# A change to a kernel

A Trainium2 kernel in raw Bass. Each change is traced through the code before it is run; then its result is given, and at the end why.

## The inputs

From the reference program:

~~~python
kernel_name = 'mk_seq_postln_d2_jaxref_r4_d88a14'
~~~

The reference program's inputs, by name, type and shape:

~~~text
L0_attn_x: float32 [4, 2048, 256]
L0_attn_Wq: float32 [256, 256]
L0_attn_bq: float32 [256]
L0_attn_Wk: float32 [256, 256]
L0_attn_bk: float32 [256]
L0_attn_Wv: float32 [256, 256]
L0_attn_bv: float32 [256]
L0_attn_Wo: float32 [256, 256]
L0_attn_bo: float32 [256]
L0_attn_orf: float32 [64, 16]
L0_ffn_w_gate: float32 [704, 256]
L0_ffn_w_up: float32 [704, 256]
L0_ffn_w_down: float32 [256, 704]
L1_attn_wq: float32 [256, 256]
L1_attn_wk_a: float32 [64, 256]
L1_attn_wk_b: float32 [256, 64]
L1_attn_wv_a: float32 [64, 256]
L1_attn_wv_b: float32 [256, 64]
L1_attn_wo: float32 [256, 256]
L1_ffn_w_router: float32 [256, 8]
L1_ffn_wi: float32 [8, 256, 1024]
L1_ffn_wo: float32 [8, 1024, 256]
~~~

## The kernel

This version passes the check below. Parts that the changes do not touch are left out, as marked.

~~~python
from collections import Counter
from contextlib import ExitStack
from itertools import chain
import numpy as np
import concourse.bass as bass
from concourse import mybir
F32 = mybir.dt.float32
BF16 = mybir.dt.bfloat16
I32 = mybir.dt.int32
U32 = mybir.dt.uint32
ALU = mybir.AluOpType
ACT = mybir.ActivationFunctionType
AX = mybir.AxisListType.X
P = 128
NT = 64
D = 256
# ... lines 17 to 29 left out
def keys_order(b):
# ... lines 31 to 33 left out
    for C in range(4 * b, 4 * b + 4):
# ... lines 35 to 42 left out
    yield [("kv", 16 * b + 14)]
    yield [("kv", 16 * b + 15), ("kvs", b)]
    yield [("kvt", b)]
def queries_order(b, chunks, way):
    stats = None
    for c in chunks:
# ... lines 49 to 59 stand in the diff
        stats = C
    yield []
    yield [("ap0", C)]
def beside_queries(plan, b, keys, weights):
    behind = {"q": (0, 2), "nq": (2,), "pq": (0, 1, 0, 1), "num": (0, 2), "o": (0, 1)}
    for units in queries_order(b, range(4), 0):
        plan += units + next(weights, [])
        for name, C in (u[:2] for u in units if u[0] in behind):
# ... lines 68 to 173 left out
def make_plan():
    plan, prepared, ready, rows, bg = [], set(), set(), set(), []
# ... lines 176 to 209 left out
        units = next(mx, None)
        if units:
            plan.extend(units)
            rows.update(u[1:] for u in units if u[0] == "R2")
# ... lines 214 to 219 stand in the diff
        beside_queries(plan, b, k, w)
        together(plan, k)
        if b == 1:
            together(plan, w)
            plan.extend(("rl", C) for C in range(8, CH))
    together(plan, queries_order(3, (0, 2), 0), queries_order(3, (1, 3), 1), chain(inputs_order(0), inputs_order(1)))
    plan.append(("phase1",))
# ... lines 227 to 234 left out
    for T in range(-1, NT + 7):
# ... lines 236 to 259 left out
        if T in (6, 8, 10, 12):
# ... lines 261 to 325 left out
        for stages in (("ob", "oc"), ("od",), ("oe",), ("og",)):
# ... lines 327 to 348 left out
        self.eng, self.seen = eng, {}
    def wait_ge(self, sem, value):
        if self.seen.get(sem.name, 0) < value:
            self.eng.wait_ge(sem, value)
            self.seen[sem.name] = value
A_STAGES = ("S", "R1", "pt", "pa", "px", "pp", "pv")
D_STAGES = ("M", "fo", "r6", "r8", "im")
def program(nc, t, ctx):
    plan = make_plan()
    at, a_no, d_no = {}, {}, {}
    before = {s: {} for s in ("num", "o", "wt")}
# ... lines 360 to 362 left out
        at[step] = times[step[0]]
# ... lines 364 to 369 left out
    def sem(name):
        return ctx.enter_context(nc.semaphore(name))
# ... lines 372 to 374 left out
    bank = lambda i, n=1: ps[:, 512 * i:512 * (i + n)]
# ... lines 376 to 407 left out
    WT = {n: take(f"W{n}T", [P, 2, 256]) for n in "qkvo"}
    bqk = {n: take(f"b{n}", [P, 2]) for n in "qk"}
    bvo = {n: take(f"b{n}", [P, 256]) for n in "vo"}
    Wblk = take("Wblk", [P, 512])
    n8 = take("n8", [P, 8])
    nq = take("nq", [P, 2, 96])
# ... lines 414 to 421 left out
    va = [take(f"va{i}", [P, 4, 16, 32]) for i in range(2)]
    ns = [take(f"ns{i}", [P, 4, 16]) for i in range(2)]
    phi = [take(f"phi{i}", [P, 1024]) for i in range(3)]
    phq = [take(f"phq{i}", [P, 4, 512]) for i in range(2)]
    rB = take("rB", [P, 512])
# ... lines 427 to 429 left out
    aT = [take(f"aT{i}", [P, 2, 512]) for i in range(2)]
# ... lines 431 to 554 left out
    for e, o in enumerate((0, 8192, 24576, stack_at, 4096, 12288, 16384, 28672)):
        top[0] = o
        wi.append(take(f"wi_e{e}", [P, 2, 1024]))
        wo.append(take(f"wo_e{e}", [P, 8, 256]))
    eo = [dram(f"eo{g}", (SLOTS + 1, D)) for g in range(2)]
    x1d = dram("x1d", (8192, D))
    x2d = dram("x2d", (8192, D))
    qd = dram("qd", (4, 6, 256, 2048), BF16)
    kd = dram("kd", (4, 6, 256, 2048), BF16)
    vdr = dram("vdr", (4, 16, 4, P, P))
    rd = dram("rd", (4, 512))
    (pe_k, pe_v, pe_kn, pe_phi, pe_kv, pe_kvt, pe_q, pe_nq, pe_pq, pe_den, pe_num, pe_o, pe_wt, pe_tt, pe_up,
     pe_dn, pe_fold, pe_A, pe_D, pe_V, pe_xt, pe_eu, pe_ed) = (sem(n) for n in (
# ... lines 568 to 580 stand in the diff
     pool_ps, pool_R2, pool_at) = (sem(n) for n in (
        "pool_setup", "pool_res", "pool_k2", "pool_phi", "pool_q", "pool_pq", "pool_eps",
        "pool_eps1", "pool_rstd", "pool_shift", "dve_wr", "pool_qx", "pool_ps", "pool_R2", "pool_at"))
    (ld_ident, ld_k, ld_v, ld_n, ld_orf, ld_q, ld_o, ld_selq, ld_w, ld_l1, ld_l2, ld_xc, ld_eb, ld_route, ld_rows, ld_at, ld_pk, ld_den) = (
        sem(n) for n in ("ld_ident", "ld_k", "ld_v", "ld_n", "ld_orf", "ld_q", "ld_o", "ld_selq", "ld_w", "ld_l1",
                         "ld_l2", "ld_xc", "ld_eb", "ld_route", "ld_rows", "ld_at", "ld_pk", "ld_den"))
    st_clear, st_x1, st_x2, st_parts, st_rd = (sem(n) for n in ("st_clear", "st_x1", "st_x2", "st_parts", "st_rd"))
    ld_x = [sem(f"ld_x{i}") for i in range(8)]
    ld_xk, ld_xq, ld_qk, ld_gp = (
        [sem(f"{n}{i}") for i in range(2)]
        for n in ("ld_xk", "ld_xq", "ld_qk", "ld_gp"))
    st_vst = [sem(f"st_vst{i}") for i in range(3)]
    ld_qm = [sem(f"ld_qm{i}") for i in range(4)]
    ld_we = [sem(f"ld_we{i}") for i in range(8)]
    ld_gx, st_of, st_fin, pool_of, dve_iv, pe_yt, act_yt = (
        sem(n) for n in ("ld_gx", "st_of", "st_fin", "pool_of", "dve_iv", "pe_yt", "act_yt"))
    st_er = [sem(f"st_er{i}") for i in range(6)]
# ... lines 598 to 617 left out
    v_bank = lambda C, g: bank(5 + g if C < 4 else 0)
    def tensor_program(eng):
        w = Once(eng)
        def mm(out, a, b, start=True, stop=True, skip=False):
            return eng.matmul(out, a, b, start=start, stop=stop, skip_group_check=skip)
        def tr(out, a, n=P):
            return eng.transpose(out, a, ident[0:n, 0:n])
        def k(C, ht):
# ... lines 626 to 628 left out
            if C < 4:
                if ht and C:
                    w.wait_ge(act_kn, at["kn", C - 1])
# ... lines 632 to 635 left out
            elif C % 4:
                w.wait_ge(act_kn, at["kn", C - 1])
            else:
                w.wait_ge(dve_kvt, C // 4)
            mm(o, WT["k"][:, 0, ht * P:(ht + 1) * P], xk[i][:, 0, :], True, False)
# ... lines 641 to 652 stand in the diff
                for k in range(2):
                    d = mm(v_bank(C, g)[:, 256 * j:256 * j + 256], xk[i][:, k, (2 * g + j) * P:(2 * g + j + 1) * P], WT["v"][:, k, :], k == 0, k == 1)
            d.then_inc(pe_v, 1)
        def kn(C):
# ... lines 657 to 663 stand in the diff
            d.then_inc(pe_kn, 1)
        def phi_(n):
            C, j = divmod(n, 4)
            w.wait_ge(act_k, at["k", C, 1])
            w.wait_ge(dve_setup, 4)
            if n:
                w.wait_ge(dve_phi, n)
            for ht in range(2):
                d = mm(bank(1 + ht), kT[C % 2][:, ht, j * P:(j + 1) * P], Wblk)
            d.then_inc(pe_phi, 1)
# ... lines 674 to 680 stand in the diff
            for G in range(4):
                for k in range(4):
                    h = 8 * (G // 2) + 2 * k + G % 2
# ... lines 684 to 689 stand in the diff
            w.wait_ge(act_kn, at["kn", 4 * b + 3])
            tr(bank(0)[:, 0:P], kvS[:, 0:P])
            tr(bank(0)[:, P:2 * P], kvS[:, P:2 * P]).then_inc(pe_kvt, 1)
        def wt(m, a):
            w.wait_ge(dve_wr, 3 * (m + 1))
# ... lines 695 to 700 stand in the diff
                if m == 2:
                    d = tr(bank(7)[0:n, kt * P:(kt + 1) * P], wxn[:, kt * 704 + a * P:kt * 704 + a * P + n])
                else:
                    d = tr(bank(7)[:, kt * P:kt * P + n], wxn[0:n, a * 256 + kt * P:a * 256 + (kt + 1) * P], n)
            d.then_inc(pe_wt, 1)
        def q(C, ht):
            i, b4 = C % 2, way_of(C)["banks"][0]
# ... lines 708 to 711 left out
            elif former(C) is not None:
                w.wait_ge(dve_o, at["o", former(C), 1])
            elif C:
                w.wait_ge(dve_kvt, 4)
# ... lines 716 to 718 left out
            mm(bank(b4), WT["q"][:, 1, ht * P:(ht + 1) * P], xq_[i][:, 1, :], False, True).then_inc(pe_q, 1)
        def nq_(C):
            b4 = way_of(C)["banks"][0]
# ... lines 722 to 724 left out
            mm(bank(b4)[0:96, :], nq[:, 0, :], way_of(C)["q2"][:, 0, :], True, False)
            mm(bank(b4)[0:96, :], nq[:, 1, :], way_of(C)["q2"][:, 1, :], False, True).then_inc(pe_nq, 1)
        def pq(C, ht, g):
            i, (b4, b5, b7) = C % 2, way_of(C)["banks"]
# ... lines 729 to 735 stand in the diff
                w.wait_ge(act_pq, at["pq", former(C), 1, 1])
            else:
                w.wait_ge(dve_phi, 64 if C else 0)
            for k in range(2):
                p = 2 * g + k
                mm(bank(b5 + k), Wblk[:, P * p:P * p + P], qT[i][:, ht, :], True, False)
            w.wait_ge(dve_nq, 3 * at["nq", C])
            w.wait_ge(pool_setup, 6)
            for k in range(2):
                d = mm(bank(b5 + k), selq[0:96, 4 * ht + 2 * g + k, :], way_of(C)["stk"][0:96, :], False, True)
            d.then_inc(pe_pq, 1)
        def num(C, ht):
            b4, b5, b7 = way_of(C)["banks"]
            phq = way_of(C)["phq"]
            V, Dn = kvV[C // 4 % 2], kvD[C // 4 % 2]
            w.wait_ge(pool_pq, at["pq", C, ht, 1])
            w.wait_ge(dve_kvt, C // 4 + 1)
            if ht:
                w.wait_ge(dve_rec, at["num", C, 0])
            elif former(C) is not None:
                w.wait_ge(dve_o, at["o", former(C), 0])
            else:
# ... lines 758 to 768 stand in the diff
                d = mm(bank(b4)[32 * k:32 * k + 32, :], V[:, 4 * ht + k, :], phq[ht][:, k, :])
            d.then_inc(pe_num, 1)
# ... lines 771 to 778 stand in the diff
                for k in range(2):
                    T = 2 * g + j
                    d = mm(bank(bb)[:, 256 * j:256 * j + 256], aT[C % 2][:, k, T * P:(T + 1) * P], WT["o"][:, k, :], k == 0, k == 1)
            d.then_inc(pe_o, 1)
        def phase1():
            w.wait_ge(dve_o, 32)
            w.wait_ge(act_wt, 18)
        def fold(i):
# ... lines 787 to 791 left out
            elif i == 1:
                w.wait_ge(act_fold, 1)
                for o in range(2):
                    d = mm(bank(6)[0:64, P * o:P * o + P], wkb[:, o, :], rot[:, o, :])
            elif i == 2:
                w.wait_ge(ld_l2, 64)
                w.wait_ge(dve_vst, 4)
                w.wait_ge(act_fold, 2)
# ... lines 800 to 854 left out
        def for_act(*step):
            w.wait_ge(act_A, max(0, a_no[step] - (1 if beside_ffn(step) else 3)))
# ... lines 857 to 860 left out
        def pt(b, c, k):
# ... lines 862 to 864 left out
            else:
                w.wait_ge(act_norm, c + 1)
                w.wait_ge(act_fold, 3)
# ... lines 868 to 872 left out
        def pa(b, c):
            w.wait_ge(act_A, a_of("pt", b, c, 1))
# ... lines 875 to 877 left out
            mm(o, wkaT[:, 1, :], x2T[:, 1, :], False, True).then_inc(pe_A, 1)
        def px(b, c):
            w.wait_ge(act_A, a_of("pt", b, c, 1))
# ... lines 881 to 886 left out
        def pp(b, c, qk, ht):
            w.wait_ge(act_fold, 2)
# ... lines 889 to 892 left out
            else:
                w.wait_ge(act_A, a_of("pa", b, c))
                d = mm(o, wkR[0:64, ht * P:(ht + 1) * P], lat[0:64, :])
            d.then_inc(pe_A, 1)
        def pv(b, c, j):
            w.wait_ge(act_A, a_of("pa", b, c))
            o = for_act("pv", b, c, j)
            mm(o[:, 0:256], lat[64:128, j * P:(j + 1) * P], wvb[64:128, :]).then_inc(pe_A, 1)
# ... lines 901 to 912 left out
        def S(n, st, i):
# ... lines 914 to 918 left out
            mm(o, KS[0:98, s, kt * P:(kt + 1) * P], QS[0:98, s, qc * 512:(qc + 1) * 512]).then_inc(pe_A, 1)
        def V(n, st):
            x = at["V", n, st]
            qc, kt = divmod(st, 16)
            w.wait_ge(act_A, a_of("S", n, st, 3))
            if kt == 0 and at["c1", n, qc] > 1:
                w.wait_ge(act_Ob, at["c1", n, qc] - 1)
# ... lines 926 to 928 left out
        def fo(T):
            b, q4 = T // 16, T // 4 % 4
            w.wait_ge(ld_at, 64 * at["og", 4 * b + 3, q4])
            w.wait_ge(act_fold, 3)
# ... lines 933 to 936 left out
        def r6(g):
# ... lines 938 to 940 left out
            mm(o, trib[:, P:2 * P], M.rearrange("p a b c -> p (a b c)")).then_inc(pe_D, 1)
        def r8(g):
            o = for_dve("r8", g)
            mm(o, trib[:, 0:P], M.rearrange("p a b c -> p (a b c)")).then_inc(pe_D, 1)
        def phase3():
            w.wait_ge(act_Ob, 64)
            w.wait_ge(act_A, a_no["phase3",])
# ... lines 948 to 954 left out
        def xt(g, b):
            w.wait_ge(ld_gx, 160 * (g + 1))
            if at["xt", g, b] > 1:
                w.wait_ge(act_xt, at["xt", g, b] - 1)
# ... lines 959 to 961 left out
        def eu(g, e, n):
            i, fs, x = e % 2, ((0, 1, 2), (3, 4, 5), (6, 7))[n], at["eu", g, e, n]
            w.wait_ge(act_xt, at["xt", g, (160 * e + 159) // P])
            w.wait_ge(ld_we[e], 32)
            if x > 3:
                w.wait_ge(act_eu, x - 3)
# ... lines 968 to 973 left out
        def ed(g, e):
            w.wait_ge(act_eu, at["eu", g, e, 2])
            if at["ed", g, e] > 1:
                w.wait_ge(act_ed, at["ed", g, e] - 1)
            for k in range(2):
                for f in range(8):
                    d = mm(bank(4)[:, 160 * k:160 * k + 160], wo[e][:, f, k * P:(k + 1) * P], h3[e % 2][:, f, :], f == 0, f == 7)
            d.then_inc(pe_ed, 1)
        def yt(g, b):
            x = 10 * g + b
            w.wait_ge(act_ed, 8 * g + (P * b + P - 1) // 160 + 1)
            w.wait_ge(act_yt, x)
            c = P * (b % 5)
# ... lines 987 to 993 stand in the diff
        for step in plan:
            if step[0] in stages:
                stages[step[0]](*step[1:])
    def scalar_program(eng):
        w = Once(eng)
        def copy(out, a):
            return eng.activation(out, a, ACT.Copy, bias=0.0, scale=1.0)
        def k(C, ht):
            w.wait_ge(pe_k, at["k", C, ht])
            w.wait_ge(ld_k, 32)
# ... lines 1004 to 1009 stand in the diff
                w.wait_ge(dve_phi, 4 * (C - 1))
            copy(flat(ns[C % 2]), k_bank(C, 1)[:, 0:64]).then_inc(act_kn, 1)
        def phi_(n):
            w.wait_ge(dve_phi, n + 1)
            eng.activation(phi[n % 3], phi[n % 3], ACT.Exp, bias=0.0, scale=1.0).then_inc(act_phi, 1)
        def kvs(b):
            w.wait_ge(pe_kv, 16 * (b + 1))
            w.wait_ge(pe_kvt, b)
            copy(kvS, bank(3)[:, 0:256]).then_inc(act_kvs, 1)
        def magnitude(c, xn):
            return eng.activation(c, xn, ACT.Abs, bias=0.0, scale=RAISE)
        def wa(m):
# ... lines 1022 to 1024 left out
        def xa(G):
# ... lines 1026 to 1028 left out
        def ha(p):
            w.wait_ge(dve_qh, QH * p + 5)
            magnitude(hc, hn[p % 2]).then_inc(act_ha, 1)
        def wt(m, a):
            w.wait_ge(pe_wt, at["wt", m, a])
# ... lines 1034 to 1039 left out
        def q(C, ht):
            b4 = way_of(C)["banks"][0]
            w.wait_ge(pe_q, at["q", C, ht])
            w.wait_ge(ld_q, 32)
            if C > 1:
                w.wait_ge(pe_num, at["num", C - 2, 1])
            eng.activation(qT[C % 2][:, ht, :], bank(b4), ACT.Identity, bias=bqk["q"][:, ht:ht + 1], scale=1.0).then_inc(act_q, 1)
        def nq_(C):
            b4 = way_of(C)["banks"][0]
            w.wait_ge(pe_nq, at["nq", C])
            if former(C) is not None:
                w.wait_ge(pe_num, at["num", former(C), 1])
            else:
                w.wait_ge(pe_kv, 64 if C else 0)
            copy(way_of(C)["stk"][0:96, :], bank(b4)[0:96, :]).then_inc(act_nq, 1)
        def pq(C, ht, g):
            b5 = way_of(C)["banks"][1]
            w.wait_ge(pe_pq, at["pq", C, ht, g])
            if former(C) is not None:
                w.wait_ge(pe_num, at["num", former(C), ht])
            elif C:
                w.wait_ge(pe_kv, 64)
# ... lines 1062 to 1064 left out
        def fold(i):
            w.wait_ge(pe_fold, i + 1)
            if i == 0:
                copy(flat(wqR), bank(6)).then_inc(act_fold, 1)
            elif i == 1:
                copy(wkR[0:64, :], bank(6)[0:64, 0:256]).then_inc(act_fold, 1)
            elif i == 3:
                copy(wo1[:, :, 256:264], bank(6)[:, 0:16].rearrange("p (a b) -> p a b", a=2)).then_inc(act_fold, 1)
# ... lines 1073 to 1109 left out
        def pt(b, c, k):
# ... lines 1111 to 1113 left out
            copy(x2T[:, k, :], o).then_inc(act_A, 1)
        def pa(b, c):
# ... lines 1116 to 1118 left out
            copy(lat, o).then_inc(act_A, 1)
        def px(b, c):
            o = from_pe("px", b, c)
            T0 = 16 * b + 4 * c
            copy(L[:, T0:T0 + 4, :].rearrange("p a b -> p (a b)"), o[:, 0:32]).then_inc(act_A, 1)
        def pp(b, c, qk, ht):
            w.wait_ge(pool_ps, 4 * (at["ps", b, c, qk] - 1))
            o = from_pe("pp", b, c, qk, ht)
            copy(pres[:, ht, :], o).then_inc(act_A, 1)
        def pv(b, c, j):
# ... lines 1129 to 1132 left out
            copy(vst[i][:, :, 0:16], o[:, 0:256].rearrange("p (a b) -> p a b", a=16)).then_inc(act_A, 1)
        def R1(n, qc):
            w.wait_ge(ld_rows, 128 * (at["R1", n, qc] - 1))
            o = from_pe("R1", n, qc)
            copy(mres[0:16, :], o[0:16, 0:P]).then_inc(act_A, 1)
        def S(n, st, i):
# ... lines 1139 to 1142 left out
            eng.activation(Pb[(u - 1) % 9], o, ACT.Exp, bias=0.0, scale=0.25).then_inc(act_A, 1)
        def c1(n, qc):
# ... lines 1145 to 1147 left out
            copy(Ob, bank(3)).then_inc(act_Ob, 1)
        def r2(g):
            w.wait_ge(dve_r1, g + 1)
            eng.activation(pr, tmp, ACT.Exp, bias=0.0, scale=1.0).then_inc(act_r2, 1)
        def xt(g, b):
# ... lines 1153 to 1160 left out
            copy(xT[:, :, c:c + P], bank(0)[:, 0:256].rearrange("p (k t) -> p k t", k=2)).then_inc(act_xt, 1)
        def eu(g, e, n):
# ... lines 1163 to 1166 left out
            eng.activation(flat(h3[i][:, fs[0]:fs[1], :]), bank(1 + (x - 1) % 3)[:, 0:160 * (fs[1] - fs[0])], ACT.Relu,
                           bias=0.0, scale=1.0).then_inc(act_eu, 1)
        def ed(g, e):
# ... lines 1170 to 1174 left out
            copy(yT[:, :, c:c + 160], bank(4)[:, 0:320].rearrange("p (k t) -> p k t", k=2)).then_inc(act_ed, 1)
        def yt(g, b):
            x = 10 * g + b
            w.wait_ge(pe_yt, x + 1)
            if x > 5:
# ... lines 1180 to 1186 stand in the diff
        for step in plan:
            if step[0] in stages:
                stages[step[0]](*step[1:])
    def vector_program(eng):
# ... lines 1191 to 1193 left out
        def quant(x, n, sc, rs, xn, own, made):
            eng.tensor_reduce(rs, blk(x), AX, ALU.max, apply_absolute_value=True).then_inc(own, 1)
            w.wait_ge(own, made + 1)
            eng.tensor_scalar(sc, rs, 1.0 / 6.0, 1e-12, ALU.mult, ALU.max).then_inc(own, 1)
            w.wait_ge(own, made + 2)
            eng.reciprocal(rs, sc).then_inc(own, 1)
            w.wait_ge(own, made + 3)
            eng.tensor_scalar(rs, rs, -(1.0 - 2.0 ** -24), None, ALU.mult).then_inc(own, 1)
            w.wait_ge(own, made + 4)
            eng.tensor_tensor(blk(xn), blk(x), wide(rs, n // 16, 16), ALU.mult).then_inc(own, 1)
        def norm_stats(x, step, tiles=4):
# ... lines 1205 to 1208 left out
            d.then_inc(dve_bn, 1)
            w.wait_ge(dve_bn, n)
            for j in range(tiles):
                d = eng.bn_aggr(mv[:, i, j, :], stat[:, i % 4, j, :])
            d.then_inc(dve_ag, 1)
        def norm_apply(x, of, tiles=4):
# ... lines 1215 to 1218 left out
            d.then_inc(dve_norm, 1)
        def setup():
            eng.memset(Wblk, 0.0).then_inc(dve_setup, 1)
            for v in va:
                eng.memset(v, 1.0).then_inc(dve_setup, 1)
            w.wait_ge(ld_orf, 128)
            eng.tensor_scalar(Wblk, Wblk, 0.5, None, ALU.mult).then_inc(dve_setup, 1)
            eng.memset(W[:, 1280:1536], 0.0).then_inc(dve_setup, 1)
        def wq(m):
# ... lines 1228 to 1230 left out
        def wb(m, i):
            w.wait_ge(act_wq, m + 1)
            w.wait_ge(dve_wr, 3 * m + i)
            if i == 0:
                d = eng.scalar_tensor_tensor(out=wxn, in0=wc, scalar=LEAST, in1=wxn, op0=ALU.max, op1=ALU.add)
            elif i == 1:
                d = eng.scalar_tensor_tensor(out=wxn, in0=wc, scalar=LEAST, in1=wxn, op0=ALU.max, op1=ALU.subtract)
# ... lines 1238 to 1253 stand in the diff
            w.wait_ge(act_kn, C + 1)
            if n > 2:
                w.wait_ge(pe_kv, n - 2)
            eng.tensor_tensor(phi[n % 3].rearrange("p (a b) -> p a b", a=16), bank(1, 2).rearrange("p (a b) -> p a b", a=16),
                              wide(ns[C % 2][:, j, :], 16, 64), ALU.add).then_inc(dve_phi, 1)
        def kvt(b):
            w.wait_ge(pe_kvt, b + 1)
            w.wait_ge(pool_setup, 5)
            if b > 1:
                w.wait_ge(pe_num, at["num", 4 * b - 5, 1])
            V, Dn = kvV[b % 2], kvD[b % 2]
            kv = bank(0)[:, 0:256].rearrange("p (a b) -> p a b", a=8)
# ... lines 1266 to 1268 left out
            eng.tensor_copy(Dn[64:128, :, 16:32], kv[64:128, :, 16:32]).then_inc(dve_kvt, 1)
        def nq_(C):
            f, b4, x = way_of(C), way_of(C)["banks"][0], 3 * at["nq", C]
            stk, m2, sr = f["stk"], f["m2"], f["sr"]
            w.wait_ge(act_nq, at["nq", C])
            if C == 13:
                w.wait_ge(pe_kv, 64)
            eng.tensor_tensor(sr[0:96, :], bank(b4)[0:96, :], stk[0:96, :], ALU.subtract).then_inc(dve_nq, 1)
            w.wait_ge(dve_nq, x - 2)
            eng.tensor_copy(stk[32:64, :], sr[32:64, :])
            eng.tensor_copy(m2[64:96, :], sr[64:96, :]).then_inc(dve_nq, 1)
            w.wait_ge(dve_nq, x - 1)
            eng.tensor_tensor(stk[64:96, :], sr[64:96, :], m2[64:96, :], ALU.subtract).then_inc(dve_nq, 1)
        def num(C, ht):
# ... lines 1283 to 1295 stand in the diff
            w.wait_ge(pool_res, C + 1)
            x = X[:, 4 * C + 2 * g:4 * C + 2 * g + 2, :]
            eng.tensor_tensor(x, bank(bb).rearrange("p (a b) -> p a b", a=2), x, ALU.add).then_inc(dve_o, 1)
        def st0(C):
            w.wait_ge(dve_o, at["o", C, 1])
            norm_stats(X[:, 4 * C:4 * C + 4, :], ("st0", C))
        def ap0(C):
            norm_apply(X[:, 4 * C:4 * C + 4, :], ("st0", C))
        def fold(i):
            if i == 0:
                w.wait_ge(pe_o, 32)
                for v in vst:
                    eng.memset(v, 1.0).then_inc(dve_vst, 1)
                eng.memset(lat[:, 0:P], 1.0 / D).then_inc(dve_vst, 1)
# ... lines 1310 to 1313 left out
        def qx(G):
            i = G % 2
            w.wait_ge(dve_norm, norm_at["ap0", G])
            if G < 2:
                w.wait_ge(pe_v, 32)
# ... lines 1319 to 1325 left out
        def up(T):
# ... lines 1327 to 1331 left out
            eng.tensor_tensor(hh[p % 2][:, 704 * b:704 * b + 704].rearrange("p (a b) -> p a b", a=2),
                              bank(2, 2).rearrange("p (a b) -> p a b", a=2)[:, :, 0:352],
                              sg[b].rearrange("p (a b) -> p a b", a=2), ALU.mult).then_inc(dve_up, 1)
# ... lines 1335 to 1341 left out
        def qb(p):
# ... lines 1343 to 1345 left out
            eng.scalar_tensor_tensor(out=hn[i], in0=hc, scalar=LEAST, in1=hn[i], op0=ALU.max, op1=ALU.add).then_inc(dve_qh, 1)
        def qc(p):
# ... lines 1348 to 1351 left out
            eng.tensor_tensor(blk(hn[i]), blk(hn[i]), wide(hs[i][0], 88, 16), ALU.mult).then_inc(dve_rh, 1)
        def da(T):
            w.wait_ge(pe_dn, T + 1)
            eng.tensor_tensor(X[:, T, :], bank(7)[:, 0:256], X[:, T, :], ALU.add).then_inc(dve_da, 1)
# ... lines 1356 to 1375 left out
        def ob(n, qc):
            x = at["ob", n, qc]
            w.wait_ge(ld_pk, 16 * x)
            eng.reciprocal(pk, pk).then_inc(dve_den, 1)
        def fo(T):
            w.wait_ge(ld_eb, 16 * (T // 4 + 1))
            o = from_pe("fo", T)
            w.wait_ge(act_A, a_of("px", T // 16, T // 4 % 4))
            eng.tensor_tensor(eb[:, T % 4, :], o[:, 0:256], eb[:, T % 4, :], ALU.add)
            eng.tensor_tensor(L[:, T, :], o[:, 256:264], L[:, T, :], ALU.add).then_inc(dve_D, 1)
# ... lines 1386 to 1443 left out
        def r8(g):
            o = from_pe("r8", g)
            w.wait_ge(dve_route, made[0])
            eng.tensor_tensor(pos, o, inc, ALU.add).then_inc(dve_D, 1)
# ... lines 1448 to 1477 left out
        def iv(g, j):
# ... lines 1479 to 1483 left out
            eng.tensor_tensor(mvt[j % 2], Bk[:, ks, :].unsqueeze(2).to_broadcast([P, 8, 5, 10]),
                              K5.rearrange("p k t c -> p (k t) c")[:, ks, :].unsqueeze(3).to_broadcast([P, 8, 5, 10]), ALU.mult).then_inc(dve_iv, 1)
        def im(g, j):
            o = from_pe("im", g, j)[:, 0:50].rearrange("p (a b) -> p a b", a=5)
            if j:
                w.wait_ge(dve_D, d_of("im", g, j - 1))
                eng.tensor_tensor(acc, o, acc, ALU.add).then_inc(dve_D, 1)
# ... lines 1491 to 1503 left out
        def yw(g, b):
# ... lines 1505 to 1508 left out
            eng.scalar_tensor_tensor(out=z, in0=er[:, (10 * g + b) % 6, :], scalar=gt[g][:, 0, b:b + 1], in1=z,
                                     op0=ALU.mult, op1=ALU.add).then_inc(dve_mix, 1)
        def yp(g, f):
# ... lines 1512 to 1514 left out
            for j in range(5):
                d = eng.scalar_tensor_tensor(out=z[:, j, :], in0=y[:, j, :], scalar=gt[g][:, 1, 5 * f + j:5 * f + j + 1], in1=z[:, j, :],
                                             op0=ALU.mult, op1=ALU.add)
            d.then_inc(dve_mix, 1)
            w.wait_ge(dve_mix, mix_at["yp", g, f])
# ... lines 1520 to 1526 stand in the diff
                  "yn": yn}
        for step in plan:
            if step[0] in stages:
                stages[step[0]](*step[1:])
    def pool_program(eng):
        w = Once(eng)
        def setup():
            eng.memset(nhalf, -0.5).then_inc(pool_setup, 1)
            for v in kvV + kvD:
                eng.memset(v, 0.0).then_inc(pool_setup, 1)
            w.wait_ge(ld_selq, 16)
            eng.tensor_copy(flat(selq[0:96]), flat(phq[0][0:96, 0:2, :])).then_inc(pool_setup, 1)
# ... lines 1539 to 1545 stand in the diff
            w.wait_ge(pe_kn, C - 1 if C > 1 else 0)
            x = kT[C % 2][:, ht, :]
            eng.tensor_tensor(k2[C % 2][:, ht, :], x, x, ALU.mult).then_inc(pool_k2, 1)
        def phi_(n):
            w.wait_ge(act_phi, n + 1)
            eng.tensor_scalar(phi[n % 3], phi[n % 3], 1e-6, 0.125, ALU.add, ALU.mult).then_inc(pool_phi, 1)
        def q(C, ht):
            w.wait_ge(act_q, at["q", C, ht])
            if former(C) is not None:
                w.wait_ge(pe_nq, at["nq", former(C)])
# ... lines 1556 to 1558 left out
            eng.tensor_tensor(way_of(C)["q2"][:, ht, :], x, x, ALU.mult).then_inc(pool_q, 1)
        def pq(C, ht, g):
            x = way_of(C)["phq"][ht][:, 2 * g:2 * g + 2, :]
            w.wait_ge(act_pq, at["pq", C, ht, g])
            eng.tensor_scalar(x, x, 1e-6, 0.125, ALU.add, ALU.mult).then_inc(pool_pq, 1)
        def stats(*step):
            n = stats_at[step]
            i = (n - 1) % 8
            w.wait_ge(dve_ag, n)
            w.wait_ge(pool_setup, 1)
            k = 5 if step[0] == "yp" else 4
            eng.tensor_scalar(vpe[:, i, 0:k], mv[:, i, 0:k, 1], EPS_LN, None, ALU.add).then_inc(pool_eps, 1)
            w.wait_ge(pool_eps, n)
            eng.tensor_tensor(rstd[:, i, 0:k], vpe[:, i, 0:k], nhalf[:, 0:k], ALU.pow).then_inc(pool_rstd, 1)
        def oe(n, qc):
            w.wait_ge(act_Ob, at["c1", n, qc])
            w.wait_ge(ld_den, 16 * at["oe", n, qc])
            eng.tensor_tensor(den, Ob, den, ALU.mult).then_inc(pool_at, 1)
        def st0(C):
            stats("st0", C)
        def st1(T0):
            i = (stats_at["st1", T0] - 1) % 8
            stats("st1", T0)
            eng.tensor_scalar(shift[:, i, :], mv[:, i, 0:4, 0], -1.0, None, ALU.mult).then_inc(pool_eps1, 1)
            w.wait_ge(pool_eps1, T0 // 4 + 1)
            w.wait_ge(pool_rstd, stats_at["st1", T0])
            eng.tensor_tensor(shift[:, i, :], shift[:, i, :], rstd[:, i, 0:4], ALU.mult).then_inc(pool_shift, 1)
# ... lines 1586 to 1589 left out
        def of(T0):
# ... lines 1591 to 1593 left out
            eng.tensor_tensor(c, mv[:, i, 0:4, 1], rstd[:, i, 0:4], ALU.mult).then_inc(pool_of, 1)
            w.wait_ge(pool_of, x + 1)
            eng.tensor_tensor(c, c, rstd[:, i, 0:4], ALU.mult).then_inc(pool_of, 1)
            w.wait_ge(pool_of, x + 2)
            eng.tensor_scalar(c, c, EPS_LN, None, ALU.add).then_inc(pool_of, 1)
# ... lines 1599 to 1624 left out
        def ps(b, c, qk):
            x = at["ps", b, c, qk]
            w.wait_ge(st_parts, 96 * (x - 1))
            w.wait_ge(act_A, a_of("pp", b, c, qk, 1))
# ... lines 1629 to 1635 left out
        def R2(n, qc):
            x = 3 * at["R2", n, qc]
            w.wait_ge(act_A, a_of("R1", n, qc))
# ... lines 1639 to 1671 left out
        def ys(g, f):
            w.wait_ge(dve_norm, norm_at["yn", g, f])
# ... lines 1674 to 1678 left out
        stages = {"setup": setup, "res": res, "k": k, "phi": phi_, "q": q, "pq": pq, "st0": st0, "st1": st1, "st2": st2,
                  "yp": yp, "of": of, "xb": xb, "phase2": phase2, "ps": ps, "oe": oe, "R2": R2, "gx": gx,
                  "gp": gp, "ys": ys}
        for step in plan:
            if step[0] in stages:
                stages[step[0]](*step[1:])
    def sync_program(eng):
        w = Once(eng)
        load = eng.dma_start
        rows = lambda d, T0: d[P * T0:P * T0 + 512, :].rearrange("(a p) d -> p a d", p=P)
        def fetch(C, buf, s):
            load(flat(buf), t["xT"][C, :, :]).then_inc(s, 16)
        def setup():
            load(bqk["k"], t["bk"]).then_inc(ld_k, 16)
# ... lines 1693 to 1699 stand in the diff
            load(n8, t["n8"]).then_inc(ld_n, 16)
            load(flat(nq), t["nq"]).then_inc(ld_n, 16)
            fetch(1, xk[1], ld_xk[1])
            load(ident, t["ident"]).then_inc(ld_ident, 16)
            load(flat(WT["q"]), t["WqT"]).then_inc(ld_q, 16)
# ... lines 1705 to 1710 stand in the diff
        def rl(C):
            if C == 8:
                w.wait_ge(pe_wt, 18)
            load(X[:, 4 * C:4 * C + 4, :], rows(t["x"], 4 * C)).then_inc(ld_x[C % 8], 16)
        def w0():
            w.wait_ge(dve_setup, 5)
# ... lines 1717 to 1728 left out
        def v(C, g):
            if g and C + 2 < CH:
                w.wait_ge(pe_v, at["v", C, 1])
                fetch(C + 2, xk[C % 2], ld_xk[C % 2])
        def fq(C):
# ... lines 1734 to 1736 left out
        def phase1():
            w.wait_ge(pe_o, 32)
# ... lines 1739 to 1762 left out
        def pv(b, c, j):
            i = (at["pv", b, c, j] - 1) % 3
            w.wait_ge(act_A, a_of("pv", b, c, j))
# ... lines 1766 to 1793 left out
        def oa(n, qc):
            x = at["oa", n, qc]
            w.wait_ge(act_Ob, x)
# ... lines 1797 to 1822 left out
        def ap2(T0):
            w.wait_ge(dve_norm, norm_at["ap2", T0])
# ... lines 1825 to 1855 left out
        stages = {"setup": setup, "rl": rl, "w0": w0, "wl": wl, "v": v, "fq": fq, "phase1": phase1, "ap1": ap1, "phase2": phase2,
# ... lines 1857 to 1872 left out
def layout(inputs):
    f = lambda a: np.ascontiguousarray(np.asarray(a))
    x = np.asarray(inputs["L0_attn_x"]).reshape(8192, D)
    a = {"x": f(x), "xT": f(x.reshape(CH, 512, 2, P).transpose(0, 3, 2, 1).reshape(CH, P, 1024))}
    kt = lambda w, n: f(np.asarray(w).T.reshape(-1, P, n).transpose(1, 0, 2).reshape(P, -1))
    for n in "qkvo":
# ... lines 1879 to 1886 stand in the diff
    a["wd"] = f(inputs["L0_ffn_w_down"])
    a["wq1"] = f(np.asarray(inputs["L1_attn_wq"]).reshape(2, P, D).transpose(1, 0, 2).reshape(P, -1))
    a["wkvaT"] = kt(np.concatenate([np.asarray(inputs["L1_attn_wk_a"]), np.asarray(inputs["L1_attn_wv_a"])], 0), P)
    a["wkb"] = f(np.asarray(inputs["L1_attn_wk_b"]).reshape(2, P, 64).transpose(1, 0, 2).reshape(P, -1))
    a["wvbT"] = f(np.asarray(inputs["L1_attn_wv_b"]).T)
    a["wo1T"] = kt(inputs["L1_attn_wo"], D)
    a["wo1"] = f(np.asarray(inputs["L1_attn_wo"]).reshape(2, P, D).transpose(1, 0, 2).reshape(P, -1))
    a["wr"] = f(np.asarray(inputs["L1_ffn_w_router"]).reshape(2, P, 8).transpose(1, 0, 2).reshape(P, 16))
    a["wi"] = f(np.asarray(inputs["L1_ffn_wi"]).reshape(8, 2, P, 1024).transpose(0, 2, 1, 3).reshape(8, P, 2048))
    a["wo2"] = f(np.asarray(inputs["L1_ffn_wo"]).reshape(8, 8, P, D).transpose(0, 2, 1, 3).reshape(8, P, 2048))
    n8, nq, sq = np.zeros((P, 8), np.float32), np.zeros((P, 2, 96), np.float32), np.zeros((96, 8, 2, 64), np.float32)
# ... lines 1898 to 1944 left out
~~~

## The check

Each version is built for the chip and then run in the instruction-level simulator with its race detector on. The run must end, and the outputs must be finite and agree with the reference within bounds. A version can fail by a data race, a semaphore race, a deadlock, NaN or inf, wrong values, a read of memory that it has not written, or a refusal by the build. The simulator fills memory that was never written with NaN and refuses most reads of bytes that still belong to an earlier tile. The race detector takes semaphore waits and drains, with what follows from them, as order. Queue order serves between TensorE's matmuls and transposes, except in the row-tile case below; on another engine it does not order a compute instruction's write after an earlier compute instruction's read, whatever the distance. It also counts as data races, when nothing orders them, two engines on one PSUM bank and 32-partition quadrant, reads included; two matmuls from different row tiles of one tiling mode into one bank and quadrant; and two Pool instructions in which different Q7 cores both read or both write the same 16 partitions, the cores being counted from each operand's start partition. A wait on an engine's compute instruction covers its earlier compute instructions. Most reads of SBUF or PSUM bytes last written under another tensor's name are refused, padding included.

## Change 1, to the kernel above

~~~diff
--- before.py
+++ after.py
@@ -49,11 +49,11 @@
         C = 4 * b + c
         for ht in range(2):
             yield [("q", C, ht)]
-        yield [("fq", C), ("nq", C), ("res", C)]
+        yield [("fq", C), ("nq", C)]
         for ht in range(2):
             for g in range(2):
                 yield [("pq", C, ht, g)]
-            yield [("num", C, ht)] + ([("ap0", stats)] if stats is not None and ht == 0 else [])
+            yield [("num", C, ht)] + ([("res", C)] if ht else [("ap0", stats)] if stats is not None else [])
         yield []
         for g in range(2):
             yield [("o", C, g)] + ([("st0", C)] if g else [])
@@ -214,6 +214,7 @@
     plan.append(("setup",))
     w = weights_order()
     together(plan, keys_order(0))
+    plan.append(("bo",))
     plan.append(("w0",))
     for b in range(3):
         k = keys_order(b + 1)
@@ -568,13 +569,13 @@
         "pe_k", "pe_v", "pe_kn", "pe_phi", "pe_kv", "pe_kvt", "pe_q", "pe_nq", "pe_pq", "pe_den", "pe_num", "pe_o",
         "pe_wt", "pe_tt", "pe_up", "pe_dn", "pe_fold", "pe_A", "pe_D", "pe_V", "pe_xt", "pe_eu", "pe_ed"))
     (act_k, act_kn, act_phi, act_kvs, act_q, act_nq, act_pq, act_wq, act_wt, act_xa, act_ha, act_tt, act_up, act_norm, act_fold, act_A,
-     act_Ob, act_r2, act_xt, act_eu, act_ed) = (sem(n) for n in (
+     act_Ob, act_r2, act_xt, act_eu, act_ed, act_v, pe_bo) = (sem(n) for n in (
         "act_k", "act_kn", "act_phi", "act_kvs", "act_q", "act_nq", "act_pq", "act_wq", "act_wt", "act_xa", "act_ha", "act_tt", "act_up", "act_norm",
-        "act_fold", "act_A", "act_Ob", "act_r2", "act_xt", "act_eu", "act_ed"))
-    (dve_setup, dve_v, dve_phi, dve_kvt, dve_nq, dve_rec, dve_at, dve_o, dve_bn, dve_ag, dve_norm,
+        "act_fold", "act_A", "act_Ob", "act_r2", "act_xt", "act_eu", "act_ed", "act_v", "pe_bo"))
+    (dve_setup, dve_phi, dve_kvt, dve_nq, dve_rec, dve_at, dve_o, dve_bn, dve_ag, dve_norm,
      dve_wq, dve_qx, dve_qh, dve_rh, dve_up, dve_da, dve_D, dve_mx, dve_den, dve_vst, pool_ones, dve_tri,
      dve_route, dve_r1, dve_rM, dve_slots, dve_mix) = (sem(n) for n in (
-        "dve_setup", "dve_v", "dve_phi", "dve_kvt", "dve_nq", "dve_rec", "dve_at", "dve_o",
+        "dve_setup", "dve_phi", "dve_kvt", "dve_nq", "dve_rec", "dve_at", "dve_o",
         "dve_bn", "dve_ag", "dve_norm", "dve_wq", "dve_qx", "dve_qh", "dve_rh", "dve_up", "dve_da", "dve_D", "dve_mx",
         "dve_den", "dve_vst", "pool_ones", "dve_tri", "dve_route", "dve_r1", "dve_rM", "dve_slots", "dve_mix"))
     (pool_setup, pool_res, pool_k2, pool_phi, pool_q, pool_pq, pool_eps, pool_eps1, pool_rstd, pool_shift, dve_wr, pool_qx,
@@ -641,12 +642,12 @@
             mm(o, WT["k"][:, 1, ht * P:(ht + 1) * P], xk[i][:, 1, :], False, True).then_inc(pe_k, 1)
         def v(C, g):
             i = C % 2
-            w.wait_ge(ld_v, 32)
+            w.wait_ge(ld_v, 16)
             if C < 4:
                 if C:
-                    w.wait_ge(dve_v, at["v", C - 1, g])
+                    w.wait_ge(act_v, at["v", C - 1, g])
             elif g:
-                w.wait_ge(dve_v, at["v", C, 0])
+                w.wait_ge(act_v, at["v", C, 0])
             else:
                 w.wait_ge(act_k, at["k", C, 1])
             for j in (0, 1):
@@ -657,7 +658,7 @@
             w.wait_ge(pool_k2, at["k", C, 1])
             w.wait_ge(ld_n, 32)
             if C >= 4:
-                w.wait_ge(dve_v, at["v", C, 1])
+                w.wait_ge(act_v, at["v", C, 1])
             for j in range(4):
                 for ht in range(2):
                     d = mm(k_bank(C, 1)[:, 16 * j + 8 * ht:16 * j + 8 * ht + 8], k2[C % 2][:, ht, j * P:(j + 1) * P], n8)
@@ -674,7 +675,7 @@
         def kv(n):
             C, j = divmod(n, 4)
             w.wait_ge(pool_phi, n + 1)
-            w.wait_ge(dve_v, at["v", C, 1])
+            w.wait_ge(act_v, at["v", C, 1])
             first = n % 16 == 0
             if first and n:
                 w.wait_ge(act_kvs, n // 16)
@@ -684,6 +685,11 @@
                     d = mm(bank(3)[32 * k:32 * k + 32, 64 * G:64 * G + 64], va[C % 2][:, j, h, :], phi[n % 3][:, 64 * h:64 * h + 64],
                            first and G == 0, False, True)
             d.then_inc(pe_kv, 1)
+        def bo():
+            w.wait_ge(ld_o, 48)
+            for k in range(2):
+                d = mm(bank(7)[:, 0:256], bvo["v"][:, k * P:(k + 1) * P], WT["o"][:, k, :], k == 0, k == 1)
+            d.then_inc(pe_bo, 1)
         def kvt(b):
             w.wait_ge(act_kvs, b + 1)
             w.wait_ge(ld_ident, 16)
@@ -695,6 +701,7 @@
             w.wait_ge(ld_ident, 16)
             w.wait_ge(act_wt, at["wt", m, a] - 1)
             w.wait_ge(dve_rec, before["num"]["wt", m, a])
+            w.wait_ge(dve_setup, 6)
             w.wait_ge(dve_o, before["o"]["wt", m, a])
             n = 64 if a == 5 else P
             for kt in range(2):
@@ -729,7 +736,7 @@
             w.wait_ge(act_q, at["q", C, 1])
             w.wait_ge(dve_setup, 4)
             if C == 0:
-                w.wait_ge(dve_v, at["v", 3, 1])
+                w.wait_ge(act_v, at["v", 3, 1])
             if ht or g:
                 w.wait_ge(act_pq, at["pq", C, (2 * ht + g - 1) // 2, (g + 1) % 2])
             elif former(C) is not None:
@@ -758,11 +765,12 @@
                 w.wait_ge(act_kvs, 4 if C else 0)
             if b7 == 7:
                 w.wait_ge(act_wt, before["wt"]["num", C, ht])
+                w.wait_ge(dve_setup, 6)
             for k in range(4):
                 d = mm(bank(b7)[32 * k:32 * k + 32, :], Dn[:, 4 * ht + k, :], phq[ht][:, k, :])
             d.then_inc(pe_den, 1)
             if ht:
-                w.wait_ge(dve_at, at["num", C, 0])
+                w.wait_ge(dve_at, 2 * at["num", C, 0])
             else:
                 w.wait_ge(dve_nq, 3 * at["nq", C])
             for k in range(4):
@@ -771,8 +779,8 @@
         def o(C, g):
             b4, b5, b7 = way_of(C)["banks"]
             bb = (b7, b4)[g]
-            w.wait_ge(dve_at, at["num", C, 1])
-            w.wait_ge(ld_o, 32)
+            w.wait_ge(dve_at, 2 * at["num", C, 1] - 1 + g)
+            w.wait_ge(ld_o, 48)
             if bb == 7:
                 w.wait_ge(act_wt, before["wt"]["o", C, g])
             for j in range(2):
@@ -987,7 +995,7 @@
             for k in range(2):
                 d = tr(bank(5)[:, P * k:P * k + P], yT[:, k, c:c + P])
             d.then_inc(pe_yt, 1)
-        stages = {"k": k, "v": v, "kn": kn, "phi": phi_, "kv": kv, "kvt": kvt, "wt": wt, "q": q, "nq": nq_, "pq": pq, "num": num,
+        stages = {"k": k, "v": v, "kn": kn, "phi": phi_, "kv": kv, "bo": bo, "kvt": kvt, "wt": wt, "q": q, "nq": nq_, "pq": pq, "num": num,
                   "o": o, "phase1": phase1, "fold": fold, "tt": tt, "up": up, "dn": dn, "phase2": phase2, "pt": pt, "pa": pa, "px": px,
                   "pp": pp, "pv": pv, "M": M_, "R1": R1, "S": S, "V": V, "fo": fo,
                   "r6": r6, "r8": r8, "im": im, "phase3": phase3, "xt": xt, "eu": eu, "ed": ed, "yt": yt}
@@ -1004,6 +1012,13 @@
             if C > 1:
                 w.wait_ge(pe_phi, 4 * (C - 1))
             eng.activation(kT[C % 2][:, ht, :], k_bank(C, ht), ACT.Identity, bias=bqk["k"][:, ht:ht + 1], scale=1.0).then_inc(act_k, 1)
+        def v(C, g):
+            w.wait_ge(pe_v, at["v", C, g])
+            w.wait_ge(dve_setup, 3)
+            if C > 1:
+                w.wait_ge(pe_kv, 4 * (C - 1))
+            copy(va[C % 2][:, 2 * g:2 * g + 2, :, 0:16].rearrange("p j h d -> p (j h) d"),
+                 v_bank(C, g).rearrange("p (a b) -> p a b", b=16)).then_inc(act_v, 1)
         def kn(C):
             w.wait_ge(pe_kn, C + 1)
             if C > 1:
@@ -1180,7 +1195,7 @@
                 w.wait_ge(st_er[x % 6], 16 * (x // 6))
                 w.wait_ge(dve_mix, mix_at["yw", *divmod(x - 6, 10)])
             copy(er[:, x % 6, :], bank(5)[:, 0:256]).then_inc(act_yt, 1)
-        stages = {"k": k, "kn": kn, "phi": phi_, "kvs": kvs, "wa": wa, "xa": xa, "ha": ha, "wt": wt, "q": q, "nq": nq_, "pq": pq,
+        stages = {"k": k, "v": v, "kn": kn, "phi": phi_, "kvs": kvs, "wa": wa, "xa": xa, "ha": ha, "wt": wt, "q": q, "nq": nq_, "pq": pq,
                   "fold": fold, "tt": tt,
                   "up": up, "ap1": ap1, "phase2b": phase2b, "pt": pt, "pa": pa, "px": px, "pp": pp, "pv": pv, "R1": R1, "S": S,
                   "c1": c1, "r2": r2, "xt": xt, "eu": eu, "ed": ed, "yt": yt}
@@ -1238,16 +1253,9 @@
             else:
                 d = eng.tensor_tensor(blk(wxn), blk(wxn), wide(wsc, 96, 16), ALU.mult)
             d.then_inc(dve_wr, 1)
-        def v(C, g):
-            w.wait_ge(pe_v, at["v", C, g])
-            w.wait_ge(ld_v, 32)
-            w.wait_ge(dve_setup, 3)
-            if C > 1:
-                w.wait_ge(pe_kv, 4 * (C - 1))
-            for j in (0, 1):
-                d = eng.tensor_tensor(va[C % 2][:, 2 * g + j, :, 0:16], v_bank(C, g)[:, 256 * j:256 * j + 256].rearrange("p (a b) -> p a b", a=16),
-                                      bvo["v"].rearrange("p (a b) -> p a b", a=16), ALU.add)
-            d.then_inc(dve_v, 1)
+        def bo():
+            w.wait_ge(pe_bo, 1)
+            eng.tensor_tensor(bvo["o"], bank(7)[:, 0:256], bvo["o"], ALU.add).then_inc(dve_setup, 1)
         def phi_(n):
             C, j = divmod(n, 4)
             w.wait_ge(pe_phi, n + 1)
@@ -1283,13 +1291,15 @@
             f, (b4, b5, b7) = way_of(C), way_of(C)["banks"]
             x = at["num", C, ht]
             w.wait_ge(pe_den, x)
-            w.wait_ge(dve_at, x - 1)
+            w.wait_ge(dve_at, 2 * (x - 1))
+            if C > 1:
+                w.wait_ge(pe_o, at["o", C - 2, 1])
             eng.reciprocal(f["rB"], bank(b7)).then_inc(dve_rec, 1)
             w.wait_ge(dve_rec, x)
             w.wait_ge(pe_num, x)
-            if C > 1:
-                w.wait_ge(pe_o, at["o", C - 2, 1])
-            eng.tensor_tensor(aT[C % 2][:, ht, :], bank(b4), f["rB"], ALU.mult).then_inc(dve_at, 1)
+            for i in range(2):
+                c = slice(256 * i, 256 * i + 256)
+                eng.tensor_tensor(aT[C % 2][:, ht, c], bank(b4)[:, c], f["rB"][:, c], ALU.mult).then_inc(dve_at, 1)
         def o(C, g):
             bb = (way_of(C)["banks"][2], way_of(C)["banks"][0])[g]
             w.wait_ge(pe_o, at["o", C, g])
@@ -1520,7 +1530,7 @@
             norm_stats(z, ("yp", g, f), 5)
         def yn(g, f):
             norm_apply(xr[g][:, 5 * f:5 * f + 5, :], ("yp", g, f), 5)
-        stages = {"setup": setup, "wq": wq, "wb": wb, "v": v, "phi": phi_, "kvt": kvt, "nq": nq_, "num": num, "o": o, "st0": st0,
+        stages = {"setup": setup, "wq": wq, "wb": wb, "bo": bo, "phi": phi_, "kvt": kvt, "nq": nq_, "num": num, "o": o, "st0": st0,
                   "ap0": ap0, "fold": fold, "qx": qx, "up": up, "qa": qa, "qb": qb, "qc": qc, "da": da, "st1": st1,
                   "phase2b": phase2b, "MR": MR, "mx": mx, "ob": ob, "fo": fo, "st2": st2, "ap2": ap2, "r0": r0, "r1": r1,
                   "r3": r3, "r4": r4, "r5": r5, "r6": r6, "r7": r7, "r8": r8, "r9": r9, "r10": r10, "iv": iv, "im": im, "it": it, "yw": yw, "yp": yp,
@@ -1539,7 +1549,7 @@
         def res(C):
             x = X[:, 4 * C:4 * C + 4, :]
             w.wait_ge(ld_x[C % 8], 16 * (C // 8 + 1))
-            w.wait_ge(ld_o, 32)
+            w.wait_ge(dve_setup, 6)
             eng.tensor_tensor(x, x, bvo["o"].unsqueeze(1).to_broadcast([P, 4, D]), ALU.add).then_inc(pool_res, 1)
         def k(C, ht):
             w.wait_ge(act_k, at["k", C, ht])
@@ -1693,7 +1703,6 @@
             load(flat(WT["k"]), t["WkT"]).then_inc(ld_k, 16)
             fetch(0, xk[0], ld_xk[0])
             load(flat(WT["v"]), t["WvT"]).then_inc(ld_v, 16)
-            load(bvo["v"], t["bv"]).then_inc(ld_v, 16)
             w.wait_ge(dve_setup, 1)
             for h in range(8):
                 load(Wblk[16 * h:16 * h + 16, 64 * h:64 * h + 64], t["orfT"]).then_inc(ld_orf, 16)
@@ -1705,6 +1714,7 @@
             load(flat(WT["o"]), t["WoT"]).then_inc(ld_o, 16)
             load(bqk["q"], t["bq"]).then_inc(ld_q, 16)
             load(bvo["o"], t["bo"]).then_inc(ld_o, 16)
+            load(bvo["v"], t["bv"]).then_inc(ld_o, 16)
             load(flat(phq[0][0:96, 0:2, :]), t["selq"]).then_inc(ld_selq, 16)
             fetch(0, xq_[0], ld_xq[0])
             fetch(1, xq_[1], ld_xq[1])
@@ -1879,8 +1889,8 @@
         a[f"W{n}T"] = kt(inputs[f"L0_attn_W{n}"], D)
     for n in "qk":
         a[f"b{n}"] = f(np.asarray(inputs[f"L0_attn_b{n}"]).reshape(2, P).T)
-    for n in "vo":
-        a[f"b{n}"] = f(np.broadcast_to(np.asarray(inputs[f"L0_attn_b{n}"]).reshape(1, D), (P, D)))
+    a["bo"] = f(np.broadcast_to(np.asarray(inputs["L0_attn_bo"]).reshape(1, D), (P, D)))
+    a["bv"] = f(np.repeat(np.asarray(inputs["L0_attn_bv"]).reshape(2, P).T, P, axis=1))
     a["orfT"] = f(np.asarray(inputs["L0_attn_orf"]).T)
     a["wg"] = f(inputs["L0_ffn_w_gate"])
     a["wu"] = f(inputs["L0_ffn_w_up"])
~~~

### Trace

1. Hunks in order.
- `queries_order`: `res` leaves the `nq` unit and joins `num` with ht=1.
- `make_plan`: new step `("bo",)` after `keys_order(0)`.
- Semaphores: `dve_v` goes; `act_v` and `pe_bo` come.
- PE `v`, `kn`, `kv`, `pq`: `dve_v` becomes `act_v`; `ld_v` 32 becomes 16.
- PE `bo`: new matmul pair into bank 7.
- PE `wt` and `num`: wait `dve_setup` 6 added. PE `num` and `o`: `dve_at` now counts two per num; `ld_o` is 48.
- ACT `v`: new copy from banks 5/6 or 0 to `va`.
- DVE: `v` removed, `bo` added (writes `bvo["o"]`), `num` split into two 256-column halves.
- Pool `res`: waits `dve_setup` 6.
- SP: `bv` moves from `ld_v` to `ld_o`.
- `layout`: `bv` becomes [128,256] with bias on partitions.

2. Algebra of the bias move. Is adding bv after normalisation equal to adding it to v? `va` holds v in columns 0:16 and ones in 16:32. num is phi(q)·kv, and den is phi(q)·sum of phi(k), reciprocated with no added term. So (num + bv·den)/den = num/den + bv. Then bv passes through Wo as bv·Woᵀ, added to `bo`. `np.repeat(reshape(2,P).T, P, axis=1)` gives column k·128+m = bv[k·128+p] for every m. `bo` takes `bvo["v"][:, k*P:(k+1)*P]` as lhsT, [128,128], and `WT["o"][:, k, :]`, [128,256], with WT[p,k,n] = Wo[n, k·128+p]. So out[m,n] = Σ bv[c]·Wo[n,c] on all 128 rows. `aT` meets the same `WT["o"]`, so the channel order agrees. The values hold.

3. `ld_o` and `ld_v`. SP issues WoT, bo and bv on `ld_o`: 48, and the waits ask for all of it. `ld_v` has only WvT: 16. No partial sum is awaited in the printed lines. Whether hidden lines still name `dve_v` or `ld_v` 32 cannot be seen.

4. Bank 7 at `bo`. Who held it earlier? phi uses 1 and 2, kv 3, v 5 and 6, kvt 0; `k_bank` for C<4 is left out and could include 7. Its readers are ACT `k` and ACT `kn`. PE runs `kvt(0)` before `bo`, and that did `w.wait_ge(act_kn, at["kn", 4 * b + 3])`, which covers kn(3) and every earlier ACT k. Any such reader is finished.
After: DVE `bo` reads bank 7 and increments `dve_setup`. Next PE users are `wt` (waits `dve_setup` 6) and `num` with b7 == 7 (same). `o` into bank 7 follows its own `num` on PE. All are ordered.

5. Count of `dve_setup`: memset Wblk 1, two va memsets 3, scaling Wblk 4, memset W 5, `bo` 6. One engine makes them all, in plan order, so waits at 3, 4 and 5 keep their meaning. `bvo["o"]` is read by DVE after `pe_bo`, and PE had waited `ld_o` 48, so the load is ordered through PE. The operands are legal: one PSUM input, one SBUF input, in place elementwise, both from partition 0. Pool `res` waits 6, hence reads the finished sum.

6. ACT `v`. Input `v_bank` [128,512] becomes [128,32,16], where column 256j+16h+d maps to a=16j+h. Output slice `[:, 2g:2g+2, :, 0:16]` has j step 512 and h step 32; 16·32 = 512, so (j h) merges into 32 steps of 32. Shapes and order agree, and 512 fp32 is one bank.
Ones in `va`: ACT waits `dve_setup` 3, and PE `kv` waits `act_v`, so the memset is ordered before the read. Reuse: C=2 waits `pe_kv` 4 (kv 0..3 read va[0]); C=15 waits 56 (kv 52..55 are chunk 13, the other user of va[1]). Correct.

7. Banks of v. C=1, g=0 waits `act_v` at (0,0) before rewriting bank 5. For C≥4 in bank 0, g=1 waits (C,0), `kn` waits (C,1), and g=0 waits `act_k` (C,1). `pq` at C=0 waits (3,1), which covers (3,0) on ACT's FIFO, so banks 5 and 6 are free. Every removed `dve_v` wait has its `act_v` successor.

8. Could ACT `v` lock the queue? It waits `pe_kv` 4(C-1). If kv(4C-5) stood after v(C) in the plan, later ACT steps such as `pq` would be stuck behind it while PE needs them. The body of `keys_order` is left out. The tail yields kv 14 and kv 15 alone after the phis, which suggests a lag of about two, so kv(4C-5) goes about with phi(4C-3), inside chunk C-1. If v(C) is yielded after kv(4C-5) in that left-out body, this wait locks nothing. The wait on `act_kvs` needs kvs of the prior block, closed at the end of `keys_order(b)`. No cycle appears in the printed lines; this remains the least visible point.

9. Split `num`. x = at["num",C,ht]; the engine increments `dve_at` twice, so after num x the count is 2x. The guard before the reciprocal, `2 * (x - 1)`, makes both earlier reads of rB done. First trip: x=1, wait 0; halves give 1, 2. Second: wait 2, then 3, 4. Last, x=32: wait 62, ending at 64.
PE `num` at ht=1 waits 2·at[num,C,0] before rewriting b4, so both half reads are done.
PE `o(C,0)` waits 2x-1: first half of ht=1 and all of ht=0. It uses T=0,1, columns 0:256, for k=0,1: exactly those. It writes b7, which the reciprocal read earlier on DVE; in bank 7 it also waits `act_wt`. Meanwhile the second half reads b4, a different bank. `o(C,1)` waits 2x, reads columns 256:512 and writes b4 after both reads. No collision.

10. The moved wait `pe_o` at (C-2,1) before the reciprocal: o(C-2) lies earlier in the plan and depends on num(C-2) only, so no cycle is made. It still precedes both aT writes.

11. `res` moved. res(C) now sits with num(C,1), before o(C). DVE `o` waits `pool_res` C+1. Block 3 interleaves chunks 12/14 and 13/15; the units moved by the same amount in both ways, so 12, 13, 14, 15 remains the sequence if the round robin starts with way 0. Pool at res(0) waits `dve_setup` 6, whose `bo` step stands before every query. `beside_queries` filters on `behind`, which lacks "res". The wait adds no cycle.

12. Weighing. No certain fault was found. The riskiest new access is `o(C,0)` running while DVE still multiplies the second half; `w.wait_ge(dve_at, 2 * at["num", C, 1] - 1 + g)` closes it, with different banks for the pair. The bank 7 write in `bo` is closed by kvt's `act_kn` wait and `dve_setup` 6. The residual risk is the hidden position of v against kv on ACT's queue, which would be a deadlock. The forecast is that the version will pass.

Verdict before the run: it passes the check (chance of passing: 84 in 100).

### Result

The version passed the check. It also gave the right result on a Trainium2 chip.

## Why change 1 passed

A near version failed with a semaphore race:

~~~text
SemaphoreRace: PE (I-59) waits for semaphore $190 ld_v >= 16, which can be met by SP (I-46765) (incremented it to 16) and also by SP (I-46766) (incremented it to 32): on hardware the wait may pass after either.
~~~

From that version to this one:

~~~diff
--- before.py
+++ after.py
@@ -687,6 +687,5 @@
             d.then_inc(pe_kv, 1)
         def bo():
-            w.wait_ge(ld_v, 32)
-            w.wait_ge(ld_o, 32)
+            w.wait_ge(ld_o, 48)
             for k in range(2):
                 d = mm(bank(7)[:, 0:256], bvo["v"][:, k * P:(k + 1) * P], WT["o"][:, k, :], k == 0, k == 1)
@@ -702,5 +701,5 @@
             w.wait_ge(ld_ident, 16)
             w.wait_ge(act_wt, at["wt", m, a] - 1)
-            w.wait_ge(dve_rec, 2 * before["num"]["wt", m, a])
+            w.wait_ge(dve_rec, before["num"]["wt", m, a])
             w.wait_ge(dve_setup, 6)
             w.wait_ge(dve_o, before["o"]["wt", m, a])
@@ -760,5 +759,5 @@
             w.wait_ge(dve_kvt, C // 4 + 1)
             if ht:
-                w.wait_ge(dve_rec, 2 * at["num", C, 0])
+                w.wait_ge(dve_rec, at["num", C, 0])
             elif former(C) is not None:
                 w.wait_ge(dve_o, at["o", former(C), 0])
@@ -782,5 +781,5 @@
             bb = (b7, b4)[g]
             w.wait_ge(dve_at, 2 * at["num", C, 1] - 1 + g)
-            w.wait_ge(ld_o, 32)
+            w.wait_ge(ld_o, 48)
             if bb == 7:
                 w.wait_ge(act_wt, before["wt"]["o", C, g])
@@ -1296,9 +1295,9 @@
             if C > 1:
                 w.wait_ge(pe_o, at["o", C - 2, 1])
+            eng.reciprocal(f["rB"], bank(b7)).then_inc(dve_rec, 1)
+            w.wait_ge(dve_rec, x)
+            w.wait_ge(pe_num, x)
             for i in range(2):
                 c = slice(256 * i, 256 * i + 256)
-                eng.reciprocal(f["rB"][:, c], bank(b7)[:, c]).then_inc(dve_rec, 1)
-                w.wait_ge(dve_rec, 2 * x - 1 + i)
-                w.wait_ge(pe_num, x)
                 eng.tensor_tensor(aT[C % 2][:, ht, c], bank(b4)[:, c], f["rB"][:, c], ALU.mult).then_inc(dve_at, 1)
         def o(C, g):
@@ -1705,5 +1704,4 @@
             fetch(0, xk[0], ld_xk[0])
             load(flat(WT["v"]), t["WvT"]).then_inc(ld_v, 16)
-            load(bvo["v"], t["bv"]).then_inc(ld_v, 16)
             w.wait_ge(dve_setup, 1)
             for h in range(8):
@@ -1717,4 +1715,5 @@
             load(bqk["q"], t["bq"]).then_inc(ld_q, 16)
             load(bvo["o"], t["bo"]).then_inc(ld_o, 16)
+            load(bvo["v"], t["bv"]).then_inc(ld_o, 16)
             load(flat(phq[0][0:96, 0:2, :]), t["selq"]).then_inc(ld_selq, 16)
             fetch(0, xq_[0], ld_xq[0])
~~~

The easiest place to break was the load count. `bo` on PE is the only reader of `bvo["v"]`, and it needs that load plus WoT; DVE `bo` needs the bo load. In this version the three loads all increment `ld_o`, and every PE wait on it asks for the full 48, while `ld_v` carries only WvT and `v` waits 16, its whole total. No wait stops at a partial sum.

The near version kept `load(bvo["v"], t["bv"]).then_inc(ld_v, 16)` straight after the WvT load, with `v` waiting, by the message, for 16. Two DMAs in flight then shared one semaphore, and the message names both: the wait "can be met by SP (I-46765)" and "also by SP (I-46766)". The Trainium skill's DMA page gives the same rule: engine completions of a later DMA can fill the count before the earlier one has landed. So WvT could be read half loaded on a chip too.

The other risk, `o(C,0)` starting after half of the multiply, is kept by `w.wait_ge(dve_at, 2 * at["num", C, 1] - 1 + g)`. The near version's per-half reciprocal is not named by its message.

The trace in hindsight. The forecast was right. Step 3 decided the point that the near version fails on: `ld_o` 48 and `ld_v` 16 are full totals. Steps 4, 5 and 9 close bank 7, `dve_setup` 6 and the halves; recounting gives 2x after num x, 62 as the last guard and 64 at the end, as written. In step 6, 4·(15-1)=56 covers kv 52..55, chunk 13. One clause is too strong: in step 10, `o(C-2)` waits not on num(C-2) only but also on `ld_o` and, in bank 7, on `act_wt`; the pass shows that no cycle came of it. Steps 4, 8 and 11 rested in part on left-out lines (`k_bank`, `keys_order`, the round robin); step 8's open doubt about a deadlock on ACT's queue is settled by the pass.

To carry over. When a load is moved between semaphores or a wait on one is lowered, total the increments of all DMAs in flight on that semaphore and check that each wait asks for the full sum, leaving out only increments that are ordered after the wait or after the increments it counts, because a partial sum can otherwise be met by another DMA's increments.
